# A change to a kernel

A Trainium2 kernel in raw Bass. Each change is traced through the code before it is run; then its result is given, and at the end why.

## The inputs

From the reference program:

~~~python
kernel_name = 'mk_seq_postln_d4_jaxref_r8_47ed63'
~~~

The reference program's inputs, by name, type and shape:

~~~text
L0_attn_x: float32 [4, 1024, 256]
L0_attn_Wq: float32 [256, 256]
L0_attn_Wk: float32 [64, 256]
L0_attn_Wv: float32 [64, 256]
L0_attn_Wo: float32 [256, 256]
L0_attn_bo: float32 [256]
L0_attn_q_norm_w: float32 [16]
L0_attn_k_norm_w: float32 [16]
L0_ffn_w1: float32 [1024, 256]
L0_ffn_b1: float32 [1024]
L0_ffn_w2: float32 [256, 1024]
L0_ffn_b2: float32 [256]
L1_attn_Wxproj: float32 [129, 256]
L1_attn_Winproj: float32 [64, 256]
L1_attn_Woutproj: float32 [256, 64]
L1_attn_conv_w: float32 [256, 1, 4]
L1_attn_conv_b: float32 [256]
L1_attn_A_log: float32 [64]
L1_attn_D: float32 [256]
L1_ffn_w_gate: float32 [1024, 256]
L1_ffn_w_up: float32 [1024, 256]
L1_ffn_w_down: float32 [256, 1024]
L2_attn_Wq: float32 [256, 256]
L2_attn_bq: float32 [256]
L2_attn_Wk: float32 [256, 256]
L2_attn_bk: float32 [256]
L2_attn_Wv: float32 [256, 256]
L2_attn_bv: float32 [256]
L2_ffn_Wa: float32 [256, 768]
L2_ffn_Wp: float32 [256, 256]
L2_ffn_w_std: float32 [16]
L2_ffn_w_rec: float32 [16]
L3_attn_q_proj: float32 [256, 256]
L3_attn_k_proj: float32 [32, 256]
L3_attn_v_proj: float32 [32, 256]
L3_attn_o_proj: float32 [256, 256]
L3_attn_q_norm: float32 [32]
L3_attn_k_norm: float32 [32]
L3_ffn_gate_w: float32 [8, 256]
L3_ffn_shared_gate_w: float32 [1, 256]
L3_ffn_shared_gate_up_w: float32 [1408, 256]
L3_ffn_shared_down_w: float32 [256, 704]
L3_ffn_w13: float32 [8, 352, 256]
L3_ffn_w2: float32 [8, 256, 176]
~~~

## The kernel

This version passes the check below. Parts that the changes do not touch are left out, as marked.

~~~python
import math
from contextlib import ExitStack
import numpy as np
import concourse.bass as bass
from concourse import mybir
F32 = mybir.dt.float32
BF16 = mybir.dt.bfloat16
FR = mybir.dt.float32r
ALU = mybir.AluOpType
ACT = mybir.ActivationFunctionType
AX = mybir.AxisListType
B, T, C = 4, 1024, 256
P = 128
NT = T // P
KC = C // P
CH = 512
# ... lines 17 to 40 left out
def sbuf(nc, name, shape, dt):
    return nc.sbuf_tensor(fresh(name), shape, dt)
def psum(nc, name, shape, dt):
    return nc.psum_tensor(fresh(name), shape, dt)
class Links:
    def __init__(self, eng, sem, clear=False):
        self.eng, self.sem, self.n = eng, sem, 0
        if clear:
            eng.sem_clear(sem)
# ... lines 50 to 56 left out
    def __init__(self, nc, w):
        self.nc, self.w = nc, w
    def __call__(self, bank, n):
        w = self.w
        for _ in range(n):
# ... lines 62 to 64 left out
    busy = None
    def __init__(self, nc):
        self.nc, self.sems = nc, []
# ... lines 68 to 71 left out
    def sem(self, name):
        s = self.ctx.enter_context(self.nc.semaphore(fresh(name)))
        self.sems.append(s)
        return s
# ... lines 76 to 93 left out
def pairs(left, right):
    (lh, ll), (rh, rl) = left, right
    return [(lh, rh), (ll, rh)] if rl is None else [(lh, rh), (lh, rl), (ll, rh)]
def start_loads(sp, loads):
    for place, source, sem in loads:
        sp.dma_start(place, source).then_inc(sem, 16)
def f32(ap):
    return ap.bitcast(F32)
def blend(*programs):
# ... lines 103 to 107 left out
    while ahead:
        turn = min(ahead, key=lambda x: (x[0], x[1]))
# ... lines 110 to 113 left out
        else:
            turn[0] = max(turn[0], s)
def weave(*programs):
    for _ in blend(*programs):
        pass
# ... lines 119 to 233 stand in the diff
    return nc.gpsimd.affine_select(p, p, [[0, len(blocks)], [1, P]], ALU.is_ge, instead, base=0, channel_multiplier=-1)
def attention(nc, core, name, QK, V, Y, consts, *, D, NH, q0, k0, kv_of, kper, cap, scale, SV, U):
    NSUB = TERMS * D // 96
    ROWS = 96
    CAPB = 12 if cap else 8
    SB = CAPB // 4
    GW = 32 if D < 32 else 64
    NG = P // GW
    NSL = NT // NG
    place = tile_places(NG)
    SEG = segments(CAPB, NG, place)
    NS = len(SEG)
# ... lines 246 to 248 left out
    NC = len(chunks)
    PERG = (2 if kper else 1) * NSUB
    TB0 = 0 if kper else NSUB
    S = lambda n: core.sem(f"{name}_{n}")
# ... lines 253 to 260 left out
    ident, identf, negq = consts
# ... lines 262 to 264 left out
    with ExitStack() as c:
        def sb(n, shape, dt):
            return c.enter_context(sbuf(nc, f"{name}_{n}", shape, dt))
# ... lines 268 to 273 left out
        QT = sb("QT", [P, 4, NSUB, T], BF16)
# ... lines 275 to 385 left out
                def turn(stk, use, j):
                    if not (isinstance(use, int) and use < 1):
                        pe.wait_ge(untangled, use)
                    for t in range(NT):
                        last = nc.tensor.transpose(TP[0:ROWS, t * P:(t + 1) * P],
                                                   stk[:, t, j * ROWS:(j + 1) * ROWS], ident[:, :])
                    last.then_inc(turned, 1)
# ... lines 393 to 702 left out
    def __init__(self, nc, c, core, name, raw, low, raw_loaded, W, QK, V, SQ, banks, when):
        S = lambda n: core.sem(f"{name}_{n}")
        self.nc, self.raw, self.low, self.raw_loaded, self.W, self.banks, self.when = (
            nc, raw, low, raw_loaded, W, banks, when)
        self.QK, self.V, self.SQ = QK, V, SQ
        self.high = [c.enter_context(sbuf(nc, f"{name}_xh{i}", [P, KC, P], FR)) for i in range(2)]
        self.high_done, self.split, self.made, self.moved = S("high"), S("split"), S("made"), S("moved")
    def tensor(self, pe):
        cols = self.W[0].shape[2]
# ... lines 712 to 724 left out
        nq, nv = self.QK.shape[2], self.V.shape[2]
        def move(t):
            act.wait_ge(self.made, t + 1)
            src = self.banks[t % 2]
            nc.scalar.activation(self.SQ[:, t, :], src[:, 0:nq], ACT.Square)
            nc.scalar.activation(self.QK[:, t, :], src[:, 0:nq], ACT.Copy)
            nc.scalar.activation(self.V[:, t, :], src[:, nq:nq + nv], ACT.Copy).then_inc(self.moved, 1)
# ... lines 732 to 743 left out
    def gpsimd(self, pool):
        for t in range(NT):
            yield self.when(t)
            pool.wait_ge(self.high_done, t + 1)
            at = slice(t * P, (t + 1) * P)
            self.nc.gpsimd.tensor_tensor(self.low[:, :, at], self.raw[:, :, at], f32(self.high[t % 2][:, :, :]),
                                         ALU.subtract).then_inc(self.split, 1)
# ... lines 751 to 753 left out
        S = lambda n: core.sem(f"{name}_{n}")
        self.nc, self.moved, self.QK, self.SQ, self.RT, self.when = nc, moved, QK, SQ, RT, when
        self.V, self.SV, self.SVT, self.e50, self.cosw, self.sinw, self.ps = V, SV, SVT, e50, cosw, sinw, ps
        self.R = c.enter_context(sbuf(nc, name + "_rms", [P, NT, 20], F32))
        self.ss_done, self.root_done, self.link, self.p_link, self.scaled = (
            S("ss"), S("root"), S("v"), S("p"), S("inverse"))
# ... lines 760 to 762 left out
        q4 = self.QK[:, :, :].rearrange("p t (h d) -> p t h d", d=16)
        r4 = self.RT[:, :, :].rearrange("p t (h d) -> p t h d", d=16)
# ... lines 765 to 779 left out
    def normalise(self, eng, a, e):
        q4 = self.QK[:, :, :].rearrange("p t (h d) -> p t h d", d=16)
        return eng.tensor_tensor(q4[:, a:e], q4[:, a:e], self.R[:, a:e, :].unsqueeze(3).broadcast_to(
            [P, e - a, 20, 16]), ALU.mult)
    def vector(self, dve):
        nc, R = self.nc, self.R
        links = Links(dve, self.link)
        def sums(i):
            a, e = self.CHUNKS[i]
            dve.wait_ge(self.moved, e)
            links(nc.vector.tensor_reduce(R[:, a:e, :], self.SQ[:, a:e, :].rearrange("p t (h d) -> p t h d", d=16),
                                          AX.X, ALU.add))
# ... lines 792 to 815 left out
        nc, SV = self.nc, self.SV
        links = Links(pool, self.p_link)
# ... lines 818 to 846 left out
    D, NH, K0, ROWS, GW, NG, NSL, NPB, LAG = 16, 16, 256, 96, 32, 4, 2, 4, 2
    def __init__(self, nc, c, core, name, norm, QK, V, SVT, Y, consts, banks, when):
        S = lambda n: core.sem(f"{name}_{n}")
        self.nc, self.norm, self.QK, self.V, self.SVT, self.Y, self.when = nc, norm, QK, V, SVT, Y, when
        self.ident, self.identf, self.negk = consts
        self.place = tile_places(self.NG)
        self.SEG = segments(SEG0, self.NG, self.place)
        self.NS = len(self.SEG)
        sb = lambda n, shape, dt=F32: c.enter_context(sbuf(nc, f"{name}_{n}", shape, dt))
# ... lines 856 to 885 left out
        nc, NS, NH = self.nc, self.NS, self.NH
# ... lines 887 to 953 left out
        links = Links(pool, self.pool_link)
# ... lines 955 to 989 left out
        nc, NS, NH = self.nc, self.NS, self.NH
# ... lines 991 to 1096 left out
class Front:
    def __init__(self, nc, c, core, name, raw, low, raw_loaded, W, Y, consts, e50, rope, pace):
        sb = lambda n, shape, dt=F32: c.enter_context(sbuf(nc, f"{name}_{n}", shape, dt))
        banks = [c.enter_context(psum(nc, f"{name}_bank{i}", [P, CH * n], F32)) for i, n in enumerate((2, 2, 1, 1))]
        QK, V = sb("qk", [P, NT, 320]), sb("v", [P, NT, 64])
        SV, SVT = sb("sv", [P, NT, 4, 32]), sb("svt", [P, 4, 2])
        with ExitStack() as early:
            SQ = early.enter_context(sbuf(nc, name + "_sq", [P, NT, 320], F32))
            RT = early.enter_context(sbuf(nc, name + "_rot", [P, NT, 320], F32))
            self.project = Project(nc, early, core, name + "_p", raw, low, raw_loaded, W, QK, V, SQ, banks,
                                   lambda t: pace(t * 1.5))
            ps = banks[3][:, 0:8].rearrange("p (h s) -> p h s", h=4)
            self.norm = NormRope(nc, early, core, name + "_r", self.project.moved, QK, SQ, RT, V, SV, SVT, e50, *rope,
                                 ps, lambda i: pace(float(np.interp(i, range(5), (6.0, 11.5, 17.0, 23.0, 28.0)))))
        self.attention = CappedAttention(nc, c, core, name + "_a", self.norm, QK, V, SVT, Y, consts, banks,
                                         lambda g: pace(33.0 + 2.7 * g))
    def tensor(self, pe):
        yield from blend(self.project.tensor(pe), self.norm.tensor(pe), self.attention.tensor(pe))
    def vector(self, dve):
        yield from blend(self.norm.vector(dve), self.attention.vector(dve))
    def scalar(self, act):
# ... lines 1118 to 1125 stand in the diff
    S = lambda n: core.sem(f"{name}_{n}")
    made, added, link, var_done, root, scaled, normed, turned, high_taken, taken, stored = (
        S("made"), S("added"), S("v"), S("var"), S("root"), S("scaled"), S("normed"), S("turned"),
        S("high_taken"), S("taken"), S("stored"))
# ... lines 1130 to 1144 stand in the diff
        NM = c.enter_context(sbuf(nc, name + "_nm", [P, NT], F32))
        turned_tile = lambda t: tp[t % NB][:, :].rearrange("p (k n) -> p k n", k=KC)
        place = lambda i, t: XT[i][:, :, t * P:(t + 1) * P]
        summed = lambda t: ps[t % NB][:, :] if light else X[:, t, :]
        with nc.Block() as block:
            @block.tensor
            def _(pe):
                def turn(t):
                    pe.wait_ge(normed, t + 1)
                    if front and t < NB:
                        front.wait_bank(pe, t)
                    if t >= NB:
                        pe.wait_ge(taken, t - NB + 1)
                    for k in range(KC):
                        last = nc.tensor.transpose(tp[t % NB][:, k * P:(k + 1) * P], X[:, t, k * P:(k + 1) * P],
                                                   identf[:, :])
                    last.then_inc(turned, 1)
                def turn_y(t):
                    if t >= 2:
                        pe.wait_ge(y_taken, t - 1)
                    for k in range(KC):
# ... lines 1166 to 1174 left out
                for t in range(NT):
                    if arrives and t % (NT // NCH) == 0:
                        pe.wait_ge(*arrives[t * NCH // NT])
                    if turning:
                        pe.wait_ge(y_taken, t + 1)
                    if front:
                        front.wait_tile(pe, t)
                        if t < NB:
                            front.wait_bank(pe, t)
                    for j in range(NP):
                        if n >= NB:
                            pe.wait_ge(normed if light else added, n - NB + 1)
                        mms = ([(identf[:, :], X[:, t, :], (0, C))] if light else []) + list(product(t, j))
# ... lines 1188 to 1190 left out
                        last.then_inc(made, 1)
                        n += 1
                    if turning and t + 2 < NT:
# ... lines 1194 to 1208 stand in the diff
                    dve.wait_ge(root, t + 1)
                    links(nc.vector.reciprocal(RS[:, t:t + 1], RS[:, t:t + 1]))
                    nc.vector.scalar_tensor_tensor(NM[:, t:t + 1], MV[:, t, 0:1], -1.0, RS[:, t:t + 1], ALU.mult,
                                                   ALU.mult).then_inc(scaled, 1)
                def take(t):
                    dve.wait_ge(high_taken, t + 1)
                    low_part(nc, place(1, t), turned_tile(t), place(0, t)).then_inc(taken, 1)
                n = 0
                for t in range(NT):
                    for j in range(NP):
# ... lines 1219 to 1221 left out
                        src = ps[n % NB][:, :]
                        if light:
                            pass
                        elif gates[j] is None:
                            nc.vector.tensor_tensor(X[:, t, :], X[:, t, :], src, ALU.add).then_inc(added, 1)
                        else:
                            nc.vector.scalar_tensor_tensor(X[:, t, :], src, gates[j](t), X[:, t, :],
                                                           ALU.mult, ALU.add).then_inc(added, 1)
# ... lines 1230 to 1232 left out
                    links(nc.vector.bn_stats(ST[:, t, :], summed(t)))
                    nc.vector.bn_aggr(MV[:, t, :], ST[:, t, :]).then_inc(var_done, 1)
                    if t:
# ... lines 1236 to 1245 stand in the diff
                    act.wait_ge(scaled, t + 1)
                    nc.scalar.activation(X[:, t, :], summed(t), ACT.Identity, bias=NM[:, t:t + 1],
                                         scale=RS[:, t:t + 1]).then_inc(normed, 1)
                def take(t):
                    act.wait_ge(turned, t + 1)
                    nc.scalar.activation(place(0, t), turned_tile(t), ACT.Copy).then_inc(high_taken, 1)
                def take_y(t):
                    act.wait_ge(y_turned, t + 1)
                    nc.scalar.activation(YT[:, :, t * P:(t + 1) * P],
                                         yp[t % 2][:, :].rearrange("p (k n) -> p k n", k=KC),
                                         ACT.Copy).then_inc(y_taken, 1)
# ... lines 1257 to 1261 left out
                for t in range(NT):
                    if turning and t + 2 < NT:
                        take_y(t + 2)
                    act.wait_ge(var_done, t + 1)
                    nc.scalar.activation(RS[:, t:t + 1], MV[:, t, 1:2], ACT.Sqrt, bias=eps[:, :]).then_inc(root, 1)
                    if out is None and t >= LAG + 1:
# ... lines 1268 to 1285 stand in the diff
            nc, name, XT, H, weights, bias, arrives)
        self.order = [(h, f) for h in range(NCH) for f in range(NF)]
        S = lambda n: core.sem(f"{name}_{n}")
        self.made, self.activated, self.read, self.high_done, self.split, self.link = (
            S("made"), S("activated"), S("read"), S("high"), S("split"), S("v"))
    def place(self, c, first, second):
        nc = self.nc
        self.first, self.second = first, second
        self.G = [c.enter_context(sbuf(nc, f"{self.name}_g{i}", [P, CH], F32)) for i in range(2)]
    def parts(self, n):
# ... lines 1296 to 1331 left out
        links = Links(dve, self.link)
# ... lines 1333 to 1344 left out
    def gpsimd(self, pool):
        if self.bias is not None:
            return
        for n in range(len(self.order)):
            pool.wait_ge(self.high_done, n + 1)
            high, low = self.parts(n)
            self.nc.gpsimd.tensor_tensor(low, self.G[n % 2][:, :], f32(high), ALU.subtract).then_inc(self.split, 1)
def scan_mixer(nc, core, name, loads, XTP, XT, W1X, W1IN, CW, CB, NA, XC, HM):
    S = lambda n: core.sem(f"{name}_{n}")
# ... lines 1354 to 1356 left out
        banks = [c.enter_context(psum(nc, f"{name}_ps{i}", [P, CH], F32)) for i in range(8)]
        ps = [b[0:SS, :] for b in banks]
        def sb(n):
            return c.enter_context(sbuf(nc, f"{name}_{n}", [SS, CH], F32))
# ... lines 1361 to 1365 left out
            def _(sp):
                start_loads(sp, loads)
# ... lines 1368 to 1423 left out
            def _(pool):
                nc.gpsimd.tensor_tensor(XT[:, 1, :], f32(XTP[0][:, 1, :]), f32(XTP[1][:, 1, :]),
                                        ALU.add).then_inc(joined, 1)
# ... lines 1427 to 1438 left out
    S = lambda n: core.sem(f"{name}_{n}")
    made, moved = S("made"), S("moved")
# ... lines 1441 to 1443 left out
    sc, dec, outp, outd, st, stz, link = (S("scores"), S("decayed"), S("out"), S("out_taken"), S("state_updated"),
                                          S("state_zeroed"), S("v"))
    with ExitStack() as c:
        def sb(n, shape):
            return c.enter_context(sbuf(nc, f"{name}_{n}", shape, F32))
# ... lines 1449 to 1454 left out
        ps = [c.enter_context(psum(nc, f"{name}_ps{i}", [P, 512], F32)) for i in range(4)]
# ... lines 1456 to 1459 left out
            def _(sp):
                start_loads(sp, loads)
# ... lines 1462 to 1517 left out
            def _(pool):
                pool.wait_ge(moved, 4)
                for m in range(KC):
                    nc.gpsimd.tensor_tensor(QS[:, m, :].rearrange("p (t i) -> p t i", i=P),
                                            Q[:, m, :].rearrange("p (t i) -> p t i", i=P),
                                            CS[:, m, :].unsqueeze(1).broadcast_to([P, NT, P]),
                                            ALU.mult).then_inc(qs_done, 1)
# ... lines 1525 to 1609 left out
    at, a = [], 0
# ... lines 1611 to 1623 left out
        def sb(name, shape, dt=F32):
            return ctx.enter_context(sbuf(nc, name, shape, dt))
        W, RAW = {}, {}
# ... lines 1627 to 1631 left out
        WH = {n: sb("h_" + n, RESIDENT[n], FR) for n in SPLIT}
        X, XTH, XTL = sb("X", [P, NT, C]), sb("XTh", [P, KC, T], FR), sb("XTl", [P, KC, T], FR)
        Y = sb("Y", [P, NT, C])
        ident = sb("ident", [P, P], BF16)
        negq, negk = sb("negqb", [P, P], BF16), sb("negkb", [P, P], BF16)
        ones = sb("ones", [LOW + 1, P], FR)
        BIAS = {n: sb("bias_" + n, [LOW + 1, C], FR) for n in ("bo", "b2")}
        diag = sb("diag", [P, KC, P])
        NA = sb("NA", [SS, 1])
        e50, eps = sb("e50", [P, 1]), sb("eps", [P, 1])
        ROPE = [[sb(f"{n}w{i}", [P, NT, 2, D]) for n in ("cos", "sin")] for i, D in ((0, 16), (3, 32))]
        scratch = {f"{n}_{x}": nc.dram_tensor(f"cut_{n}_{x}", s, F32, kind="Internal").ap()
                   for n, s in SCRATCH.items() for x in "hl"}
        for n, s in TERN.items():
            scratch[n] = nc.dram_tensor(f"tern_{n}", s, F32, kind="Internal").ap()
        Core.busy = Busy(nc, WH["w0qkv"])
# ... lines 1648 to 1668 left out
                def _(pe):
                    weave(made.tensor(pe), front.tensor(pe))
                @block.vector
                def _(dve):
                    weave(made.first(dve), made.rest(dve), made.high(dve), front.vector(dve))
                @block.scalar
                def _(act):
                    weave(made.scalar(act), front.scalar(act))
                @block.gpsimd
                def _(pool):
                    weave(made.begin(pool), made.low(pool), front.gpsimd(pool))
# ... lines 1680 to 1689 left out
        self.nc, self.W, self.WH, self.RAW, self.dram, self.scratch = nc, W, WH, RAW, dram, scratch
        self.ident, self.negq, self.negk, self.ones, self.BIAS, self.diag = ident, negq, negk, ones, BIAS, diag
        self.NA, self.e50, self.eps, self.ROPE = NA, e50, eps, ROPE
        sb = lambda n, shape, dt=F32: c.enter_context(sbuf(nc, n, shape, dt))
        self.A, self.A2, self.onesf = sb("absum", [P, 2]), sb("absum2", [P, 2]), sb("onesf", [P, P])
        self.zeros, self.BH = sb("zeros", [LOW + 1, C]), sb("bias_high", [LOW + 1, C])
        self.NW, self.SC, self.WS = sb("neg_tern", [P, NF * C]), sb("head_scales", [P, 3, 16]), sb("wa_given", [P, KC, 3 * C])
# ... lines 1697 to 1699 left out
        self.wa, self.wal = raw_and_low(nc, c, "t_wa", [P, KC, 3 * C])
        self.wah = sb("t_wah", [P, KC, 3 * C], FR)
        self.PR = {n: sb("s_" + n, s) for n, s in PREPARE.items()}
        self.ps = c.enter_context(psum(nc, "set_ps", [P, 2], F32))
        self.first_loaded, self.tern_loaded, self.loaded, self.link, self.red, self.summed, self.rooted, self.al = (
            core.sem(n) for n in ("first_loaded", "tern_loaded", "loaded", "set_v", "reduced", "summed", "rooted", "set_a"))
# ... lines 1706 to 1709 left out
        self.pieces = [(n, k, a, min(a + CUT, w)) for n, w in (("w1g", FF), ("w1u", FF), ("wup", UPW), ("w2", 3 * C)) for k in range(KC)
                       for a in range(0, w, CUT)]
# ... lines 1712 to 1716 left out
        self.later = {n: t for n, t in everything.items() if n not in self.FIRST}
        self.all_loaded = 16 * (len(self.later) + 1)
    def place(self, ap, piece):
        n, k, a, e = piece
        return ap[:, k, a:e] if k is not None else ap[:, a:e, :].rearrange("p f n -> p (f n)")
# ... lines 1722 to 1734 left out
        pieces, cuts, scratch = self.pieces, self.cuts, self.scratch
# ... lines 1736 to 1795 left out
        cosw, sinw = self.ROPE[(0, 3).index(i)]
        w, cos, sin = PR[f"qkw{i}"], PR[f"cos{i}"], PR[f"sin{i}"]
        h2 = cos.shape[2]
# ... lines 1799 to 1892 left out
def batch(nc, whole, b, more, x_loaded, dram, out, W, WH, X, XT, Y0, ident, negq, negk, ones, BIAS, diag, NA, e50,
# ... lines 1894 to 1898 left out
    def dense(YT, w, bias=None):
        def product(t, j):
            for k in range(KC):
                yield YT[:, k, tok(t)], w[:, k, :], (0, C)
            if bias is not None:
                yield ones[:, :], bias[:, :], (0, C)
        return product
# ... lines 1906 to 1914 left out
    with Core(nc) as core:
        core.sems += x_loaded
        with ExitStack() as c:
            TW = {n: c.enter_context(sbuf(nc, "f0_" + n, s, FR)) for n, s in TERN.items()}
            tern_sent = core.sem("f0_sent")
            with ExitStack() as c2:
                YT = c2.enter_context(sbuf(nc, "a0yt", [P, KC, T], F32))
                close_layer(nc, core, "c0", X, XT, identf, eps, dense(YT, W["w0o"], BIAS["bo"]), light=True,
                            arrives=[(s, 16) for s in x_loaded], turning=(Y0, YT, 4),
                            loads=[(f32(TW[n][:, :, :]), scratch[n], tern_sent) for n in TERN])
            H = [c.enter_context(sbuf(nc, "f0h" + n, [P, NF, T], FR)) for n in "hl"]
            front = Hidden(nc, core, "f0", XT, H, lambda f, side, k: (TW["w0f1"][:, k, tok(f)],), bias=W["b1"],
                           arrives=(tern_sent, 16 * len(TERN)))
            close_layer(nc, core, "c1", X, XT, identf, eps, hidden(H, (TW["w0f2"],), BIAS["b2"]), front=front)
    with ExitStack() as wide:
        WS = {n: [wide.enter_context(sbuf(nc, f"{n}_{x}", [P, KC, 3 * C], FR)) for x in "hl"]
# ... lines 1931 to 1937 stand in the diff
            ring = Ring(nc, c, core, scratch)
            if more:
                raw, low = raw_and_low(nc, c, "next_xt", [P, KC, T])
                xt_sent = core.sem("next_xt_sent")
                source = dram["xt"][:, :, T:(B + 1) * T]
                xt_loads = [(raw[:, :, :], source[:, :, bass.ds(b * T, T)], xt_sent)]
            else:
                xt_loads = []
            with ExitStack() as c2:
# ... lines 1947 to 1964 stand in the diff
                next_x = (source[:, bass.ds(b * NT, NT), :], x_loaded)
                moe = Experts(nc, c, core, "h3", ring, X, XT, identf, both("wr"), W["idx"][:, :], eps,
                              scratch["gates"], given, next_x, stamps((0.0, 0.0), (0.22, 38.0), (1.0, 228.0),
# ... lines 1968 to 1972 left out
                    def _(sp):
                        weave(moe.sync(sp))
                    @block.tensor
                    def _(pe):
                        weave(moe.tensor(pe), ahead.tensor(pe))
                    @block.vector
                    def _(dve):
                        weave(moe.vector(dve), ahead.vector(dve))
                    @block.scalar
                    def _(act):
                        weave(moe.scalar(act), ahead.scalar(act))
                    @block.gpsimd
                    def _(pool):
                        weave(moe.gpsimd(pool), ahead.gpsimd(pool))
            else:
                moe = Experts(nc, c, core, "h3", ring, X, XT, identf, both("wr"), W["idx"][:, :], eps,
                              scratch["gates"], given, None, lambda s: s, False)
                with nc.Block() as block:
                    @block.sync
                    def _(sp):
                        weave(moe.sync(sp))
                    @block.tensor
                    def _(pe):
                        weave(moe.tensor(pe))
                    @block.vector
                    def _(dve):
                        weave(moe.vector(dve))
                    @block.scalar
                    def _(act):
                        weave(moe.scalar(act))
# ... lines 2003 to 2009 stand in the diff
            w1h, w1 = ({n: c.enter_context(sbuf(nc, f"{x}_{n}", SCRATCH[n], FR)) for n in ("w1g", "w1u", "w1d")}
                       for x in "hs")
            sent = whole.sem("w1_loaded")
            with ExitStack() as c2:
# ... lines 2014 to 2019 left out
                def product(t, j):
                    yield HM[:, tok(t)], W["w1out"][:, :], (0, C)
                    for k in range(KC):
                        yield XC[:, k, tok(t)], diag[:, k, :], (k * P, (k + 1) * P)
                close_layer(nc, core, "c2", X, XT, identf, eps, product, light=True, loads=w_loads)
            H = [c.enter_context(sbuf(nc, "f1h" + n, [P, NF, T], FR)) for n in "hl"]
# ... lines 2026 to 2032 stand in the diff
            dt_sent = whole.sem("m2_decays_loaded")
            retention(nc, core, "m2", [(DT[:, :, :], dram["dt"], dt_sent)], XT, WS["w2"], (w_sent, 64), W["w2b"], DT,
                      dt_sent, W["cs"], W["kvs"][:, :], W["gc"], W["bm"][:, :], W["w2bv"][:, :], X2T)
# ... lines 2036 to 2055 stand in the diff
        self.scratch, self.uph, self.upl = scratch, sb("uph", [P, KC, 6 * P]), sb("upl", [P, KC, 6 * P])
        self.dnh, self.dnl = sb("dnh", [P, 3, C]), sb("dnl", [P, 3, C])
        self.up_loaded = [core.sem(f"f3_up_loaded{i}") for i in range(2)]
        self.down_loaded = [core.sem(f"f3_down_loaded{i}") for i in range(2)]
# ... lines 2060 to 2064 left out
    def load_up(self, sp, p):
        un = self.units(p)
        a, e = UNITS[un[0][2]][0], UNITS[un[-1][2]][1]
        for t, s in ((self.uph, "wup_h"), (self.upl, "wup_l")):
            sp.dma_start(f32(t[p % 2][:, :, 0:e - a]), self.scratch[s][:, :, a:e]).then_inc(self.up_loaded[p % 2], 16)
    def load_down(self, sp, p):
        un = self.units(p)
        a, n = un[0][2], len(un)
        for t, s in ((self.dnh, "wdn_h"), (self.dnl, "wdn_l")):
            sp.dma_start(f32(t[p % 2][:, 0:n, :]), self.scratch[s][:, a:a + n, :]).then_inc(self.down_loaded[p % 2], 16)
class Experts:
    def __init__(self, nc, c, core, name, ring, X, XT, identf, WR, IDX, eps, gates, out, next_x, pace, shared):
        S = lambda n: core.sem(f"{name}_{n}")
# ... lines 2078 to 2109 left out
        def sb(n, s, dt=F32):
            return c.enter_context(sbuf(nc, f"{name}_{n}", s, dt))
# ... lines 2112 to 2129 left out
    def bank(self, i):
        return self.acc[i // 2][:, (i % 2) * C:(i % 2 + 1) * C]
# ... lines 2132 to 2512 left out
~~~

## The check

Each version is built for the chip and then run in the instruction-level simulator with its race detector on. The run must end, and the outputs must be finite and agree with the reference within bounds. A version can fail by a data race, a semaphore race, a deadlock, NaN or inf, wrong values, a read of memory that it has not written, or a refusal by the build. The simulator fills memory that was never written with NaN and refuses most reads of bytes that still belong to an earlier tile.

## Change 1, to the kernel above

~~~diff
--- before.py
+++ after.py
@@ -119,115 +119,6 @@
 def stamps(*points):
     xs, ys = zip(*points)
     return lambda x: float(np.interp(x, xs, ys))
-def project_tokens(nc, core, name, XT, W, outs, squares=None, loads=(), fill=None, arrives=None):
-    done, free = core.sem(name + "_projected"), core.sem(name + "_taken")
-    cols = W[0].shape[2]
-    parts = [(a, min(a + 512, cols)) for a in range(0, cols, 512)]
-    with ExitStack() as c:
-        ps = [c.enter_context(psum(nc, f"{name}_ps{i}", [P, 512], F32)) for i in range(4)]
-        with nc.Block() as block:
-            @block.sync
-            def _(sp):
-                start_loads(sp, loads)
-                if fill is not None:
-                    for p in range(2):
-                        fill.load_up(sp, p)
-                        fill.load_down(sp, p)
-            @block.tensor
-            def _(pe):
-                n = 0
-                if arrives:
-                    pe.wait_ge(*arrives)
-                for t in range(NT):
-                    for a, e in parts:
-                        if n >= 4:
-                            pe.wait_ge(free, n - 3)
-                        mms = [m for k in range(KC) for m in pairs([x[:, k, t * P:(t + 1) * P] for x in XT],
-                                                                   [w[:, k, a:e] for w in W])]
-                        for i, (x, w) in enumerate(mms):
-                            last = nc.tensor.matmul(ps[n % 4][:, 0:e - a], x, w, start=(i == 0),
-                                                    stop=(i == len(mms) - 1))
-                        last.then_inc(done, 1)
-                        n += 1
-            @block.scalar
-            def _(act):
-                n = 0
-                for t in range(NT):
-                    for a, e in parts:
-                        act.wait_ge(done, n + 1)
-                        if squares is not None and a == 0:
-                            nc.scalar.activation(squares[:, t, :], ps[n % 4][:, 0:squares.shape[2]], ACT.Square)
-                        pieces = [(max(a, u), min(e, v), f, u) for u, v, f in outs if max(a, u) < min(e, v)]
-                        for j, (u, v, f, base) in enumerate(pieces):
-                            src = ps[n % 4][:, u - a:v - a]
-                            dst = f(t, u - base, v - base)
-                            if len(dst.shape) == 3:
-                                src = src.rearrange("p (h d) -> p h d", d=dst.shape[2])
-                            ins = nc.scalar.activation(dst, src, ACT.Copy)
-                            if j == len(pieces) - 1:
-                                ins.then_inc(free, 1)
-                        n += 1
-def norm_rope(nc, core, name, QK, SQ, nh, D, cosw, sinw, eps_in, PT):
-    S = lambda n: core.sem(f"{name}_{n}")
-    ss_done, root_done, link, scaled, p_link = S("ss"), S("root"), S("v"), S("inverse"), S("p")
-    h2 = D // 2
-    nq = nh - 1
-    with ExitStack() as c:
-        RT = c.enter_context(sbuf(nc, name + "_rot", [P, NT, nh * D], F32))
-        R = c.enter_context(sbuf(nc, name + "_rms", [P, NT, nh], F32))
-        q4 = QK[:, :, :].rearrange("p t (h d) -> p t h d", d=D)
-        r4 = RT[:, :, :].rearrange("p t (h d) -> p t h d", d=D)
-        def rotate(eng, links, a, e):
-            for g, (u, v) in enumerate(((0, nq), (nq, nh))):
-                n = v - u
-                for half in range(2):
-                    to, other = slice(half * h2, (half + 1) * h2), slice((1 - half) * h2, (2 - half) * h2)
-                    step = links if (g, half) == (1, 1) else links.later
-                    step(eng.tensor_tensor(
-                        r4[:, a:e, u:v, to], q4[:, a:e, u:v, other],
-                        sinw[:, a:e, g, to].unsqueeze(2).broadcast_to([P, e - a, n, h2]), ALU.mult))
-            for g, (u, v) in enumerate(((0, nq), (nq, nh))):
-                step = links if g else links.later
-                step(eng.tensor_tensor(
-                    q4[:, a:e, u:v, :], q4[:, a:e, u:v, :],
-                    cosw[:, a:e, g, :].unsqueeze(2).broadcast_to([P, e - a, v - u, D]), ALU.mult))
-            links(eng.tensor_tensor(QK[:, a:e, :], QK[:, a:e, :], RT[:, a:e, :], ALU.add))
-        def normalise(eng, links, a, e):
-            links(eng.tensor_tensor(q4[:, a:e], q4[:, a:e],
-                                    R[:, a:e, :].unsqueeze(3).broadcast_to([P, e - a, nh, D]), ALU.mult))
-        spare = c.enter_context(psum(nc, name + "_spare", [P, CH], F32))
-        with nc.Block() as block:
-            @block.tensor
-            def _(pe):
-                core.busy(spare, 12)
-                pe.wait_ge(ss_done, 1)
-                core.busy(spare, 54)
-                pe.wait_ge(scaled, 1)
-                core.busy(spare, 9)
-            @block.vector
-            def _(dve):
-                link_ = Links(dve, link)
-                link_(nc.vector.tensor_reduce(R[:, :, :], SQ[:, :, :].rearrange("p t (h d) -> p t h d", d=D),
-                                              AX.X, ALU.add))
-                nc.vector.tensor_scalar(R[:, :, :], R[:, :, :], 1.0 / D, 1e-6 if eps_in else 0.0,
-                                        ALU.mult, ALU.add).then_inc(ss_done, 1)
-                rotate(nc.vector, link_, 0, NT - PT)
-                dve.wait_ge(root_done, 1)
-                if not eps_in:
-                    link_(nc.vector.tensor_scalar(R[:, :, :], R[:, :, :], 1e-6, None, ALU.add))
-                nc.vector.reciprocal(R[:, :, :], R[:, :, :]).then_inc(scaled, 1)
-                dve.wait_ge(scaled, 1)
-                normalise(nc.vector, link_, 0, NT - PT)
-            @block.scalar
-            def _(act):
-                act.wait_ge(ss_done, 1)
-                nc.scalar.activation(R[:, :, :], R[:, :, :], ACT.Sqrt).then_inc(root_done, 1)
-            @block.gpsimd
-            def _(pool):
-                links = Links(pool, p_link)
-                rotate(nc.gpsimd, links, NT - PT, NT)
-                pool.wait_ge(scaled, 1)
-                normalise(nc.gpsimd, links, NT - PT, NT)
 def causal(nc, tile, blocks, instead):
     step = blocks[1] - blocks[0] if len(blocks) > 1 else 1
     p = tile[:, :].rearrange("p (b n) -> p b n", n=P)[:, blocks[0]:blocks[-1] + 1:step, :]
@@ -1118,8 +1009,92 @@
         yield from blend(self.project.scalar(act), self.norm.scalar(act), self.attention.scalar(act))
     def gpsimd(self, pool):
         yield from blend(self.project.gpsimd(pool), self.norm.gpsimd(pool), self.attention.gpsimd(pool))
+class Follow:
+    def __init__(self, nc, c, core, name, XT, W, parts, W_loaded=None, norm=None):
+        S = lambda n: core.sem(f"{name}_{n}")
+        self.nc, self.XT, self.W, self.parts, self.W_loaded, self.norm = nc, XT, W, parts, W_loaded, norm
+        self.projected, self.moved = S("projected"), S("moved")
+        if norm:
+            self.QK, self.nh, self.D, self.cosw, self.sinw = norm
+            shape = [P, NT, self.nh * self.D]
+            self.SQ = c.enter_context(sbuf(nc, name + "_sq", shape, F32))
+            self.RT = c.enter_context(sbuf(nc, name + "_rot", shape, F32))
+            self.R = c.enter_context(sbuf(nc, name + "_rms", [P, NT, self.nh], F32))
+            self.summed, self.rooted, self.inverted = S("summed"), S("rooted"), S("inverted")
+            self.v_link, self.p_link = S("v"), S("p")
+    def place(self, c, name):
+        self.banks = [c.enter_context(psum(self.nc, f"{name}_f{i}", [P, CH], F32)) for i in range(4)]
+    def project(self, pe, t, taken):
+        if t == 0 and self.W_loaded:
+            pe.wait_ge(*self.W_loaded)
+        pe.wait_ge(taken, t + 1)
+        for j, (a, e, pieces) in enumerate(self.parts):
+            n = t * len(self.parts) + j
+            if n >= 4:
+                pe.wait_ge(self.moved, n - 3)
+            mms = [m for k in range(KC) for m in pairs([x[:, k, t * P:(t + 1) * P] for x in self.XT],
+                                                       [w[:, k, a:e] for w in self.W])]
+            for i, (x, w) in enumerate(mms):
+                last = self.nc.tensor.matmul(self.banks[n % 4][:, 0:e - a], x, w, start=(i == 0),
+                                             stop=(i == len(mms) - 1))
+            last.then_inc(self.projected, 1)
+    def move(self, act, t):
+        nc = self.nc
+        for j, (a, e, pieces) in enumerate(self.parts):
+            n = t * len(self.parts) + j
+            act.wait_ge(self.projected, n + 1)
+            src = self.banks[n % 4]
+            if self.norm:
+                nc.scalar.activation(self.SQ[:, t, :], src[:, 0:self.nh * self.D], ACT.Square)
+            for u, v, f in pieces:
+                last = nc.scalar.activation(f(t), src[:, u:v], ACT.Copy)
+            last.then_inc(self.moved, 1)
+    def tiles(self, g):
+        return slice(2 * g, 2 * g + 2)
+    def sums(self, dve, links, g):
+        nc, at = self.nc, self.tiles(g)
+        dve.wait_ge(self.moved, 2 * g + 2)
+        links(nc.vector.tensor_reduce(self.R[:, at, :], self.SQ[:, at, :].rearrange("p t (h d) -> p t h d", d=self.D),
+                                      AX.X, ALU.add))
+        nc.vector.tensor_scalar(self.R[:, at, :], self.R[:, at, :], 1.0 / self.D, 1e-6, ALU.mult,
+                                ALU.add).then_inc(self.summed, 1)
+    def root(self, act, g):
+        act.wait_ge(self.summed, g + 1)
+        at = self.tiles(g)
+        self.nc.scalar.activation(self.R[:, at, :], self.R[:, at, :], ACT.Sqrt).then_inc(self.rooted, 1)
+    def inverse(self, dve, g):
+        dve.wait_ge(self.rooted, g + 1)
+        at = self.tiles(g)
+        self.nc.vector.reciprocal(self.R[:, at, :], self.R[:, at, :]).then_inc(self.inverted, 1)
+    def rotate(self, eng, links, g):
+        at, D, h2, nq = self.tiles(g), self.D, self.D // 2, self.nh - 1
+        q4 = self.QK[:, :, :].rearrange("p t (h d) -> p t h d", d=D)
+        r4 = self.RT[:, :, :].rearrange("p t (h d) -> p t h d", d=D)
+        for s, (u, v) in enumerate(((0, nq), (nq, self.nh))):
+            for half in range(2):
+                to, other = slice(half * h2, (half + 1) * h2), slice((1 - half) * h2, (2 - half) * h2)
+                step = links if (s, half) == (1, 1) else links.later
+                step(eng.tensor_tensor(r4[:, at, u:v, to], q4[:, at, u:v, other],
+                                       self.sinw[:, at, s, to].unsqueeze(2).broadcast_to([P, 2, v - u, h2]), ALU.mult))
+        for s, (u, v) in enumerate(((0, nq), (nq, self.nh))):
+            step = links if s else links.later
+            step(eng.tensor_tensor(q4[:, at, u:v, :], q4[:, at, u:v, :],
+                                   self.cosw[:, at, s, :].unsqueeze(2).broadcast_to([P, 2, v - u, D]), ALU.mult))
+        links(eng.tensor_tensor(self.QK[:, at, :], self.QK[:, at, :], self.RT[:, at, :], ALU.add))
+    def gpsimd(self, pool):
+        links = Links(pool, self.p_link)
+        for g in range(2):
+            pool.wait_ge(self.moved, 2 * g + 2)
+            self.rotate(self.nc.gpsimd, links, g)
+            self.normalise(pool, self.nc.gpsimd, links, g)
+    def normalise(self, eng, ops, links, g):
+        eng.wait_ge(self.inverted, g + 1)
+        at = self.tiles(g)
+        q4 = self.QK[:, at, :].rearrange("p t (h d) -> p t h d", d=self.D)
+        links(ops.tensor_tensor(q4, q4, self.R[:, at, :].unsqueeze(3).broadcast_to([P, 2, self.nh, self.D]), ALU.mult))
 def close_layer(nc, core, name, X, XT, identf, eps, product, gates=None, out=None, light=False,
-                turning=None, front=None, arrives=None, loads=()):
+                turning=None, front=None, arrives=None, loads=(), follow=None,
+                fill=None):
     gates = gates or [None]
     NP = len(gates)
     LAG = 2
@@ -1130,15 +1105,26 @@
     with ExitStack() as c:
         NB = 3 if turning else 4
         bank = lambda n: c.enter_context(psum(nc, f"{name}_{n}", [P, CH], F32))
-        full = [[bank(f"{n}{i}") for i in range(NB)] for n in ("ps", "tp")]
-        ps, tp = ([b[:, 0:C] for b in banks] for banks in full)
+        if follow:
+            full = [[bank(f"pt{i}") for i in range(NB)]] * 2
+            ps, tp = ([b[:, h * C:(h + 1) * C] for b in full[0]] for h in range(2))
+        else:
+            full = [[bank(f"{n}{i}") for i in range(NB)] for n in ("ps", "tp")]
+            ps, tp = ([b[:, 0:C] for b in banks] for banks in full)
         if front:
             front.place(c, *full)
+        if follow:
+            follow.place(c, name)
+        spare = follow.banks[3] if follow else full[0][NT % NB]
         if turning:
             Y, YT, NG = turning
             at = {t: s * NG + g for t, (s, g) in tile_places(NG).items()}
             y_turned, y_taken = S("y_turned"), S("y_taken")
-            yp = [c.enter_context(psum(nc, f"{name}_yp{i}", [P, C], F32)) for i in range(2)]
+            if follow:
+                both_y = c.enter_context(psum(nc, f"{name}_yp", [P, CH], F32))
+                yp = [both_y[:, h * C:(h + 1) * C] for h in range(2)]
+            else:
+                yp = [c.enter_context(psum(nc, f"{name}_yp{i}", [P, C], F32)) for i in range(2)]
         ST = c.enter_context(sbuf(nc, name + "_st", [P, NT, 6], F32))
         MV = c.enter_context(sbuf(nc, name + "_mv", [P, NT, 2], F32))
         RS = c.enter_context(sbuf(nc, name + "_rs", [P, NT], F32))
@@ -1194,15 +1180,27 @@
                         turn_y(t + 2)
                     if out is None and t >= LAG:
                         turn(t - LAG)
-                if out is None:
+                    if follow and t >= LAG + 2:
+                        follow.project(pe, t - LAG - 2, taken)
+                if follow:
+                    for t in range(NT - LAG, NT):
+                        turn(t)
+                        follow.project(pe, t - 2, taken)
+                    for t in range(NT - 2, NT):
+                        follow.project(pe, t, taken)
+                    if follow.norm:
+                        pe.wait_ge(follow.moved, NT)
+                        core.busy(follow.banks[0], 12)
+                elif out is None:
                     for t in range(NT - LAG, NT):
                         if t == NT - 1:
-                            core.busy(full[0][NT % NB], 6)
+                            core.busy(spare, 6)
                         turn(t)
-                    core.busy(full[0][NT % NB], 6)
+                    core.busy(spare, 6)
             @block.vector
             def _(dve):
                 links = Links(dve, link)
+                flinks = Links(dve, follow.v_link) if follow and follow.norm else None
                 if front:
                     front.vector(dve)
                 def scales(t):
@@ -1236,10 +1234,24 @@
                         scales(t - 1)
                     if out is None and t >= LAG + 2:
                         take(t - LAG - 2)
+                    if follow and follow.norm:
+                        if t == NT - 2:
+                            follow.sums(dve, flinks, 0)
+                        if t == NT - 1:
+                            follow.inverse(dve, 0)
                 scales(NT - 1)
                 if out is None:
                     for t in range(NT - LAG - 2, NT):
+                        if follow and follow.norm and t == NT - 2:
+                            follow.sums(dve, flinks, 1)
                         take(t)
+                if follow and follow.norm:
+                    follow.inverse(dve, 1)
+                    for g in (2, 3):
+                        follow.sums(dve, flinks, g)
+                        follow.rotate(nc.vector, flinks, g)
+                        follow.inverse(dve, g)
+                        follow.normalise(dve, nc.vector, flinks, g)
             @block.scalar
             def _(act):
                 def normalise(t):
@@ -1268,18 +1280,39 @@
                         take(t - LAG - 1)
                     if t:
                         normalise(t - 1)
+                    if follow and t >= LAG + 3:
+                        follow.move(act, t - LAG - 3)
+                        if follow.norm and t == NT - 1:
+                            follow.root(act, 0)
                 normalise(NT - 1)
                 if out is None:
                     for t in range(NT - LAG - 1, NT):
                         take(t)
+                        if follow:
+                            follow.move(act, t - 2)
+                            if follow.norm and t == NT - 2:
+                                follow.root(act, 1)
+                if follow:
+                    for t in range(NT - 2, NT):
+                        follow.move(act, t)
+                        if follow.norm:
+                            follow.root(act, t - NT + 4)
+            if follow and follow.norm:
+                @block.gpsimd
+                def _(pool):
+                    follow.gpsimd(pool)
             if front:
                 @block.gpsimd
                 def _(pool):
                     front.gpsimd(pool)
-            if loads:
+            if loads or fill is not None:
                 @block.sync
                 def _(sp):
                     start_loads(sp, loads)
+                    if fill is not None:
+                        for p in range(2):
+                            fill.load_up(sp, p)
+                            fill.load_down(sp, p)
 class Hidden:
     def __init__(self, nc, core, name, XT, H, weights, bias=None, arrives=None):
         self.nc, self.name, self.XT, self.H, self.weights, self.bias, self.arrives = (
@@ -1931,7 +1964,7 @@
               for n in ("w2", "wa")}
         w_sent = whole.sem("w2_wa_loaded")
         w_loads = [(f32(t[:, :, :]), scratch[f"{n}_{x}"], w_sent) for n in WS for t, x in zip(WS[n], "hl")]
-        middle(nc, whole, b, dram, scratch, W, WH, X, XT, ident, negq, negk, diag, NA, eps, WS, w_sent, w_loads, dense, hidden,
+        middle(nc, whole, b, dram, scratch, W, WH, X, XT, Y0, ident, negq, negk, diag, NA, eps, WS, w_sent, w_loads, dense, hidden,
                tok)
     with Core(nc) as core:
         with ExitStack() as c:
@@ -1947,18 +1980,18 @@
                 def sb(name, shape, dt=F32):
                     return c2.enter_context(sbuf(nc, name, shape, dt))
                 QK, V = sb("a3qk", [P, NT, 288]), sb("a3v", [P, NT, 32])
-                Y, YT = sb("a3y", [P, NT, C]), sb("a3yt", [P, KC, T])
+                YT = sb("yt", [P, KC, T])
                 with ExitStack() as c4:
-                    SQ = c4.enter_context(sbuf(nc, "a3sq", [P, NT, 288], F32))
-                    project_tokens(nc, core, "p3", XT, both("w3"),
-                                   [(0, 288, lambda t, a, e: QK[:, t, a:e]),
-                                    (288, 320, lambda t, a, e: V[:, t, 0:32])], SQ, xt_loads, fill=ring)
-                    norm_rope(nc, core, "r3", QK, SQ, 9, 32, *ROPE[1], True, 3)
-                attention(nc, core, "a3", QK, V, Y, (ident, identf, negq), D=32, NH=8, q0=0, k0=256,
+                    follow = Follow(nc, c4, core, "p3", XT, both("w3"),
+                                    [(0, 320, ((0, 288, lambda t: QK[:, t, :]), (288, 320, lambda t: V[:, t, :])))],
+                                    norm=(QK, 9, 32, *ROPE[1]))
+                    close_layer(nc, core, "c5", X, XT, identf, eps, dense(YT, W["wp"]), light=True,
+                                turning=(Y0, YT, 4), loads=xt_loads, fill=ring, follow=follow)
+                attention(nc, core, "a3", QK, V, Y0, (ident, identf, negq), D=32, NH=8, q0=0, k0=256,
                           kv_of=lambda i, u: 0, kper=False, cap=False, scale=1.0 / 16.0,
                           SV=None, U=4)
                 close_layer(nc, core, "c6", X, XT, identf, eps, dense(YT, W["w3o"]), light=True,
-                            turning=(Y, YT, 2))
+                            turning=(Y0, YT, 2))
             given = rows(out, b * NT, NT)
             if more:
                 source = dram["x"][:, NT:B * NT, :]
@@ -2003,7 +2036,7 @@
                     @block.gpsimd
                     def _(pool):
                         weave(moe.gpsimd(pool))
-def middle(nc, whole, b, dram, scratch, W, WH, X, XT, ident, negq, negk, diag, NA, eps, WS, w_sent, w_loads, dense, hidden, tok):
+def middle(nc, whole, b, dram, scratch, W, WH, X, XT, Y0, ident, negq, negk, diag, NA, eps, WS, w_sent, w_loads, dense, hidden, tok):
     identf = W["identf"]
     with Core(nc) as core:
         with ExitStack() as c:
@@ -2026,7 +2059,9 @@
             both_parts = lambda f, side, k: [w[("w1g", "w1u")[side]][:, k, tok(f)] for w in (w1h, w1)]
             front = Hidden(nc, core, "f1", XT, H, both_parts, arrives=(sent, 96))
             close_layer(nc, core, "c3", X, XT, identf, eps, hidden(H, (w1h["w1d"], w1["w1d"])), front=front)
-    with Core(nc) as core:
+    with Core(nc) as core, ExitStack() as c0:
+        QK = c0.enter_context(sbuf(nc, "a2qk", [P, NT, 512], F32))
+        V = c0.enter_context(sbuf(nc, "a2v", [P, NT, 256], F32))
         with ExitStack() as c:
             X2T = c.enter_context(sbuf(nc, "m2x", [P, KC, T], F32))
             DT = c.enter_context(sbuf(nc, "m2dt", STREAMED["dt"], F32))
@@ -2036,20 +2071,13 @@
             def product(t, j):
                 for k in range(KC):
                     yield X2T[:, k, tok(t)], identf[:, :], (k * P, (k + 1) * P)
-            close_layer(nc, core, "c4", X, XT, identf, eps, product, light=True)
-        with ExitStack() as c:
-            def sb(name, shape, dt=F32):
-                return c.enter_context(sbuf(nc, name, shape, dt))
-            QK, V = sb("a2qk", [P, NT, 512]), sb("a2v", [P, NT, 256])
-            Y, YT = sb("a2y", [P, NT, C]), sb("a2yt", [P, KC, T])
-            project_tokens(nc, core, "p2", XT, WS["wa"],
-                           [(0, 512, lambda t, a, e: QK[:, t, a:e]),
-                            (512, 768, lambda t, a, e: V[:, t, a:e])], arrives=(w_sent, 64))
-            attention(nc, core, "a2", QK, V, Y, (ident, identf, negq), D=16, NH=16, q0=0, k0=256,
-                      kv_of=lambda i, u: i * 4 + u, kper=True, cap=False, scale=0.25,
-                      SV=None, U=4)
-            close_layer(nc, core, "c5", X, XT, identf, eps, dense(YT, W["wp"]), light=True,
-                        turning=(Y, YT, 4))
+            follow = Follow(nc, c, core, "p2", XT, WS["wa"],
+                            [(0, 512, ((0, 512, lambda t: QK[:, t, :]),)),
+                             (512, 768, ((0, 256, lambda t: V[:, t, :]),))], W_loaded=(w_sent, 64))
+            close_layer(nc, core, "c4", X, XT, identf, eps, product, light=True, follow=follow)
+        attention(nc, core, "a2", QK, V, Y0, (ident, identf, negq), D=16, NH=16, q0=0, k0=256,
+                  kv_of=lambda i, u: i * 4 + u, kper=True, cap=False, scale=0.25,
+                  SV=None, U=4)
 class Ring:
     def __init__(self, nc, c, core, scratch):
         sb = lambda n, s: [c.enter_context(sbuf(nc, f"f3{n}{i}", s, FR)) for i in range(2)]
~~~

### Trace

1. Hunks in order.
 - `project_tokens` and `norm_rope` are removed.
 - `Follow` is added: four PSUM banks, SQ/RT/R buffers and semaphores projected, moved, summed, rooted, inverted, v and p.
 - `close_layer` gains `follow` and `fill`. Its ps and tp become halves of one bank, and yp becomes two halves of one bank.
 - The PE, DVE and ACT programs gain follow steps, and a gpsimd block and a sync fill appear.
 - `batch` drops `a3y`, runs c5 there with `Y0`, and reuses `Y0` for a3 and c6.
 - `middle` hoists QK and V, runs p2 inside c4, and writes a2 into `Y0`.

2. Removed blocks. `fill.load_up/load_down` and `start_loads(sp, loads)` reappear in c5's sync block with `xt_loads` and `ring`. The wait `(w_sent, 64)` reappears as `W_loaded` in `project` at t == 0. Nothing printed lost its wait.

3. PSUM space. c4 is not turning, so NB=4: 4 pt banks plus 4 follow banks make 8. c5 is turning, so NB=3: 3 + 4 + 1 (`both_y`, 512 fp32 = 2 KiB) make 8. Both fill the 8 banks exactly.

4. Shapes. p3 has one part of 320 columns. SQ takes `src[:, 0:288]` (9*32), QK 288 and V 32. `norm=(QK, 9, 32, *ROPE[1])` gives five values. p2 has parts 512 and 256, and the V piece reads `src[:, 0:256]`. Every matmul output is at most 512 fp32. The pool's added operations use SBUF operands only.

5. Does c5 deadlock? At t, PE does product(t), turn_y(t+2), turn(t-2), project(t-4). DVE does stats(t), scales(t-1), take(t-4). ACT does take_y(t+2), sqrt(t), take(t-3), normalise(t-1), move(t-5).
 - First trip of project, t=4: it waits taken>=1. DVE take(0) at t=4 needs high_taken 1, given by ACT take(0) at t=3, which needs turned 1 from PE at t=2.
 - t=6: DVE `sums(0)` waits moved 2. ACT move(1) at t=6 follows normalise(5), whose scaled 6 DVE has already given. Projected 2 came from PE at t=5.
 - t=7: DVE `inverse(0)` waits rooted 1. ACT root(0) follows move(2), with projected 3 from PE at t=6.

6. The c5 tail.
 - DVE take(4) and take(5) come first, then sums(1) waits moved 4. ACT reaches move(3) after take(5), and PE project(3) needed only taken 4.
 - ACT take(6), move(4) and root(1) (summed 2) follow. PE project(4) has taken 5.
 - take(7), move(5), move(6) and root(2) follow. DVE's sums(2) waits moved 6 and gives summed 3.
 - root(3) waits summed 4, which sums(3) gives once moved is 8. The pool needs inverted 1 and 2, given by inverse(0) and inverse(1). No cycle appears.

7. c4 uses two parts per tile. project(t), part j has n=2t+j and waits moved>=n-3. At PE t=7, project(3) has n=6,7 and waits moved 3 and 4, which are the two parts of tile 1. ACT gives move(1) at t=6. In the tail, project(7) waits moved 12, tile 5, which ACT moves right after take(7). This closes.

8. Are R, RT, SQ and QK raced? Tiles 0-3 of QK are rotated by the pool after moved 2g+2, and tiles 4-7 by DVE after the same wait in `sums`. R passes DVE to ACT (summed), ACT to DVE (rooted), DVE to user (inverted, waited even on DVE). RT slices are disjoint. The reduce-to-scale dependency goes through `links`, whose body is left out. The rotate chain uses `links` and `later` exactly where the removed function did.

9. XT reads: `project` waits `taken` t+1. take on DVE waits high_taken, so both `place(0,t)` and `place(1,t)` are written before the matmul.

10. Shared ps/tp bank in c5, NB=3. product(t) writes the left half of bank t%3, whose right half last held tile t-3.
 - ACT take(t-3) follows sqrt(t), which needs var_done t+1 and therefore made t+1. DVE take(t-3) follows that. So both come after product(t).
 - turn(t-2) writes bank (t-2)%3 after normed t-1, and after taken t-4 releases the earlier right half.
 No PE write meets a reader there. DVE take(t-3) can stand beside ACT normalise(t), a read beside a read in one bank. The Trainium skill's PSUM page counts that as a collision on silicon too.

11. The same in c4, NB=4. product(t) uses the bank whose right half holds tile t-4. ACT take(t-4) runs at its t-1, after made t. PE's waits before product(t) are normed t-3 (by then t-2) and taken t-4, which is tile t-5 only. Nothing orders ACT take(t-4) against product(t). The bytes are disjoint (columns 256-511 against 0-255), but the bank is one. In time, PE first has project(t-5), twelve matmuls of 512 or 256 columns, gated by DVE take(t-5). A 256-element copy on ACT would normally have ended.

12. The yp bank in c5. turn_y(t) waits y_taken t-1, so half t%2 is free, but ACT may be reading tile t-1 in the other half. Nothing orders them by bank. The bytes are disjoint, so neither side overwrites the other's data. The PSUM page calls a write beside a read in one bank × quadrant a collision. Two [P,C] fp32 tensors were 1 KiB each before; whether those occupied separate banks is not printed.

13. `has_written` bits: a transpose into the right half may clear bits in the bank, but turn runs only after the product group of that bank is closed. Each later group begins with start on its first matmul, so no partial sum is lost.

14. `core.busy(follow.banks[0], 12)` follows `pe.wait_ge(follow.moved, NT)`. With one part, 8 moves means all banks are read.

15. Y0: a2 writes it in middle, c5 turns it into YT, a3 then writes it in a later block, and c6 turns it. Each block ends before the next begins. The next batch's front uses it in the Experts block, after c6.

16. SBUF: QK+V (16+8 KiB) now live through retention and c4, while a2 loses 16 KiB and the a3 stage loses Y (8 KiB). The total cannot be formed from the printed lines.

17. Weighing. Dataflow, counts and names hold, with no cycle and no byte race. The riskiest new access is PE's `turn_y` or c4's product beside an ACT read in the other half of one bank. By bytes it is closed by `y_taken` and `normed`; by bank it stays open. Reads of c5's new operands are closed by `pe.wait_ge(taken, t + 1)`. A pass is the more likely forecast, with a bank conflict as the main alternative and SBUF space behind it.

Verdict before the run: it passes the check (chance of passing: 62 in 100).

### Result

The version failed with a data race.

~~~text
PsumBankConflict: PSUM bank conflict (core 0): Activation READ(c4_pt0) and the earlier PE WRITE(c4_pt0) both use PSUM bank 0, partitions 0-31, and nothing orders them: the earlier instruction is PE instruction #2402 and engine Activation is only synchronized with PE instructions through #2397.
Prior Instruction I-5817 :  PE Matmult out=[dt.float32@c4_pt0_set+128:[[512, 128], [1, 128]]] in=[dt.float32@s_identf_set:[[128, 128], [1, 128]], dt.float32@m2x_set+1536:[[2048, 128], [1, 128]]] start_tensor_calc=False stop_tensor_calc=True tile_size=(128, 128) tile_position=(0, 0)  update:S[c4_made]++1
Current Instruction I-6066 : ACT Activation wait:S[c4_turned]>=1 out=[dt.float32r@XTh_set:[[2048, 128], [1024, 2], [1, 128]]] in=[dt.float32@c4_pt0_set+256:[[512, 128], [1, 256]], 0, 1, 0] func=ActivationFunctionType.Copy  update:S[c4_high_taken]++1
~~~

## Trying a fix

Step 11 found it: PE #2402 is c4's product(4) writing `c4_pt0` columns 128-255, while ACT `take(0)` reads its right half. PE needs `high_taken`; `taken` would deadlock. Steps 10 and 12 name c5's same slip, mended by DVE order and `y_taken`.

~~~diff
--- before.py
+++ after.py
@@ -1147,6 +1147,6 @@
                     last.then_inc(turned, 1)
                 def turn_y(t):
-                    if t >= 2:
-                        pe.wait_ge(y_taken, t - 1)
+                    if t >= (1 if follow else 2):
+                        pe.wait_ge(y_taken, t if follow else t - 1)
                     for k in range(KC):
                         last = nc.tensor.transpose(yp[t % 2][:, k * P:(k + 1) * P], Y[:, at[t], k * P:(k + 1) * P],
@@ -1169,4 +1169,6 @@
                             front.wait_bank(pe, t)
                     for j in range(NP):
+                        if follow and t >= 4:
+                            pe.wait_ge(high_taken, t - 3)
                         if n >= NB:
                             pe.wait_ge(normed if light else added, n - NB + 1)
@@ -1231,8 +1233,8 @@
                     links(nc.vector.bn_stats(ST[:, t, :], summed(t)))
                     nc.vector.bn_aggr(MV[:, t, :], ST[:, t, :]).then_inc(var_done, 1)
+                    if out is None and t >= LAG + 2:
+                        take(t - LAG - 2)
                     if t:
                         scales(t - 1)
-                    if out is None and t >= LAG + 2:
-                        take(t - LAG - 2)
                     if follow and follow.norm:
                         if t == NT - 2:
@@ -1240,7 +1242,9 @@
                         if t == NT - 1:
                             follow.inverse(dve, 0)
+                if out is None:
+                    take(NT - LAG - 2)
                 scales(NT - 1)
                 if out is None:
-                    for t in range(NT - LAG - 2, NT):
+                    for t in range(NT - LAG - 1, NT):
                         if follow and follow.norm and t == NT - 2:
                             follow.sums(dve, flinks, 1)
~~~

ACT gives `high_taken` t-3 in its iteration t-1, before it needs product(t), so the wait closes without a cycle. DVE `take` now precedes the `scaled` that releases ACT's read of that bank. `y_taken` t alternates the halves of yp; its prologue is left out but likely gives take_y(0) freely. A later fault in c5 or the expert block may still be hidden, so a pass is likely but not certain. Chance of passing: 77 in 100.

The patched version passed the check.

The run confirms that the patched set of waits passes; it was not run on a chip, and no hunk was tested alone. The patch cures the fault. In c5 the `high_taken` wait adds order that the bank does not need, since tiles t and t-4 use different banks of three, and `turn_y` gives up its overlap with the copy of the other half. That the `turn_y` prologue is free of a cycle rested on left-out lines.

## Why change 1 failed

The deciding rule is in the message: two engines that use one PSUM bank and the same partitions need an order, disjoint columns or not. Before the change "ps" and "tp" were separate [P, CH] tensors of 2 KiB each, so no product shared a bank with a transposed tile. The Trainium skill's PSUM page says that such a write beside a read raises `PSUM_COLLISION`, and that colliding reads mostly return wrong data.

The trace in hindsight. Step 11 found the exact pair and wrote "Nothing orders ACT take(t-4) against product(t)", then let timing answer: "A 256-element copy on ACT would normally have ended." A likely duration is not an order. Its delay is also absent on the first trip: `follow.project` runs only for `t >= LAG + 2`, after product in the same trip, so nothing of it precedes product(4). Step 17 left the access open by bank, and that should have decided the forecast.

Step 10 left its DVE take(t-3) beside ACT normalise(t) unsettled, and step 17 dropped it. In the failing version `scales(t)` released normalise(t) just before that take, so the reads were unordered. The patched version puts the take first.

Step 12's conflict stood in the failing version too: `turn_y(t)` waited only `y_taken` t-1, while take_y(t-1) could still be reading `both_y`. The patched version waits `y_taken` t. No run showed either pair on its own.

To carry over. When a change puts two PSUM tiles into one bank, require an order (a semaphore, direct or through a chain of waits, or the end of a Block between the two) for every pair of accesses by different engines to that bank in the same 32-partition quadrant, disjoint columns included. Check the first trip that reuses a bank, and accept no estimate of duration as an order.
